# A change to a kernel

A Trainium2 kernel in raw Bass. Each change is traced through the code before it is run; then its result is given, and at the end why.

## The inputs

From the reference program:

~~~python
kernel_name = 'mk_recurrent_d1_jaxref_r8_8d5eb6'
~~~

The reference program's inputs, by name, type and shape:

~~~text
L0_attn_hidden_states: float32 [2, 1024, 512]
L0_attn_W_in: float32 [2048, 512]
L0_attn_conv_w: float32 [1024, 4]
L0_attn_conv_b: float32 [1024]
L0_attn_W_x: float32 [64, 1024]
L0_attn_W_dt: float32 [1024, 32]
L0_attn_b_dt: float32 [1024]
L0_attn_A_log: float32 [1024, 16]
L0_attn_D: float32 [1024]
L0_attn_W_out: float32 [512, 1024]
L0_ffn_gate_w: float32 [512, 8]
L0_ffn_expert_w: float32 [8, 512, 512]
~~~

## The kernel

This version passes the check below. Parts that the changes do not touch are left out, as marked.

~~~python
from contextlib import ExitStack
import concourse.bass as bass
from concourse import mybir
F32 = mybir.dt.float32
I32 = mybir.dt.int32
ALU = mybir.AluOpType
ACT = mybir.ActivationFunctionType
AX_X = mybir.AxisListType.X
P = 128
BATCH, SEQ, H = 2, 1024, 512
D_IN, N, K, R, E = 1024, 16, 4, 32, 8
TOK = BATCH * SEQ
TC = 512
NCH = TOK // TC
PER_ROW = SEQ // TC
NT = D_IN // P
HK = H // P
TT = TC // P
NG = 4
NQ = N // NG
CH = P // NG
NR = P // CH
UNITS = NR * NQ
SSM = R + 2 * N
ONES_ROW = 64
RMS_EPS, LN_EPS = 1e-6, 1e-5
LNEXP, SILU = "natural_log_exp_and_others", "silu_and_others"
TILES = NCH * NT
QUADS = NQ * TILES
RING = 4
LAST_NORMS = 12
VECTOR_TURNS = (7, 8, 9)
WARM = 26
REP = 16 * NR
RT = SEQ // P
SLOTS = 2 * RT + E - 1
ROWS = SLOTS * P
CONSTS = 2 * P + SLOTS + RT + P + BATCH * (E + 1)
POOL_QUADS = {n: (0, 1, 2) if 7 <= n < 14 else (0, 1, 2, 3) for n in range(TILES) if 2 <= n % (PER_ROW * NT) < 14}
POOL_QUADS.update({14: (2, 3), 15: (0, 1), 18: (0, 1, 2), 24: (0, 1, 2), 30: (0,)})
SLOT_STEPS = ({2: (0, 1), 3: (2, 3), 4: (4, 5), 5: (6, 7), 6: (8, 9), 7: (10, 11), 8: (12, None), 9: (13, 14), 10: (15, 16), 11: (17, 18), 12: (19, 20), 13: (21, 22)},
              {2: (None, 0), 3: (1, 2), 4: (3, 4), 5: (5, 6), 6: (7, 8), 7: (9, 10), 8: (11, 12), 9: (13, 14), 10: (15, 16), 11: (17, 18), 12: (19, 20), 13: (21, 22)})
CLEARS = {n: (4 * (n - 1), min(4 * n, SLOTS)) for n in range(1, 7)}
TAKES = [6, 7, 8, 9, 10, 11, 12, 13]
PUTS = {(0, 3): (0, 3), (1, 0): (3, 6), (1, 1): (6, 8)}
PUTS.update({(n + (n < 13), 0 if n < 13 else 3): (RT + i, RT + i + 1) for i, n in enumerate(TAKES)})
VECTOR_LOG = (0, 1, 2, 3, 4, 5, 7, 8, 10, 11, 12, 16, 17, 18, 19, 21, 23, 24, 26, 27, 28, 29, 31)
EARLY_X = {3: 1, 4: 3, 5: 5, 6: 7}
STEPS_AMONG_SCANS = (1, 3, 5, 10, 15, 19, 21, 26, 27, 29)
GATE_BEHIND = (3, 5, 9, 10, 15, 18, 19, 21, 25, 26, 27, 29, 30)
SILU_SOON = (24, 25, 26, 27, 28, 29, 30)
LATE_X = {2: 0, 3: 2, 4: 4, 5: 6}
def act_turns(k):
    return sum(j not in VECTOR_TURNS for j in range(k))
def vector_turns(k):
    return k - act_turns(k)
def pe_log(k):
    return 2 <= k < TILES and k not in VECTOR_LOG
def pe_logs(k):
    return sum(pe_log(j) for j in range(k))
def slots_at(c, t):
    return SLOT_STEPS[c // PER_ROW].get(NT * (c % PER_ROW) + t, (None, None))
def early_x(c, t):
    return EARLY_X.get(t) if c < NCH - 1 else None
def late_x(c, t):
    return LATE_X.get(t) if c < NCH - 1 else None
def split_out(c, t):
    if c % PER_ROW == 0:
        return None
    if c == NCH - 1:
        return t if t < TT else None
    return 2 * t if t < TT // 2 else None
def whole_out(c, t):
    return 2 * t + 1 if c % PER_ROW and c < NCH - 1 and t < TT // 2 else None
def pool_pairs(m):
    return sum(on_pool(k) for k in range(m))
def on_pool(m):
    return m % NQ in POOL_QUADS.get(m // NQ, ())
def dve_pairs(m):
    return m - pool_pairs(m)
def kept_states(m):
    c, rest = divmod(m, NQ * NT)
    kept = 2 * NQ * NT * ((c + 1) // 2)
    return kept + (2 * rest if c % PER_ROW < PER_ROW - 1 else 0)
def scan_moe(nc, x, wx_in, wg_in, wdt_in, wxp, wring, gate_w, means, a_log, conv_w, conv_b, d_skip,
             route_consts, bc_dram, xn_rows, xnT_rows, slot_x, slot_rows, s_rows, out):
    with ExitStack() as ctx:
        def sb(name, *shape, dtype=F32):
            return ctx.enter_context(nc.sbuf_tensor(name, [P, *shape], dtype))
        def ps(name, *shape):
            return ctx.enter_context(nc.psum_tensor(name, [P, *shape], F32))
        def sem(name):
            return ctx.enter_context(nc.semaphore(name))
# ... lines 94 to 96 left out
        rep = sb("rep", 2, NR, 2, TC)
# ... lines 98 to 112 left out
        dtu = sb("dtu", 2, TC)
        dt, u = dtu[:, 0, :], dtu[:, 1, :]
        dt_in = sb("dt_in", TC)
        x_slot = sb("x_slot", 2, H)
        xT_slot = sb("xT_slot", HK, P)
        y_slot = sb("y_slot", H)
        zeros = sb("zeros", H)
        state = sb("state", NT * UNITS)
        a_neg = sb("a_neg", NT * UNITS)
        cw, cb, dsk = sb("cw", NT * K), sb("cb", NT), sb("dsk", NT)
        ident = sb("ident", P)
        stack = sb("stack", CH)
        diag = sb("diag", P)
        rows = sb("rows", 2 * 16, dtype=I32)
        row1, row2 = rows[:, 0:16], rows[:, 16:32]
        p1, p2 = sb("p1", 16), sb("p2", 16)
        e_row = sb("e_row", BATCH * SLOTS, dtype=I32)
        w_gate = x_slot[:, 1, 0:HK * CH].rearrange("p (k e) -> p k e", k=HK)
        spare = [moe[:, i, :] for i in range(TT)]
        ident_i, stats, mv = spare[0][:, 0:P], spare[1][:, 0:96], spare[1][:, 96:128]
# ... lines 133 to 142 left out
        before, ones, slot_no = consts[:, 0:P], consts[:, P:2 * P], consts[:, 2 * P:2 * P + SLOTS]
# ... lines 144 to 148 left out
        over = spare[2][:, 256:384].rearrange("p (g j) -> p g j", j=RT)
        logit_T, past = x_slot[:, 0, :], x_slot[:, 0, 0:BATCH * SLOTS * (E - 1)].rearrange("p (b j e) -> p b j e", j=SLOTS, e=E - 1)
        x_in = rep[:, :, :, :, :].rearrange("p a r k t -> p (a r k) t")
        x_w = drive[:, 0:2, :, :].rearrange("p s r t -> p (s r) t")
        later_xnT = xy[:, 1, :, :].rearrange("p (c k) t -> p c k t", k=HK)
        sc = ps("sc_ps", NR, TC)
        y_ps, x_ps, dt_ps, f_ps = ps("y_ps", TC), ps("x_ps", TC), ps("dt_ps", TC), ps("f_ps", TC)
        pos, count = f_ps[:, 0:P], f_ps[:, P:P + BATCH * E]
# ... lines 157 to 162 left out
        def x_bank(j):
            return (x_ps[:, :], sc[:, 2, :], sc[:, 3, :])[j % 3] if j < NT else x_ps[:, :]
        def padded(j):
            if j >= NT or j % 3 == 0:
                return x_pad[:, :]
            return drive[:, 1 + j % 3, 0:2, :].rearrange("p r t -> p (r t)")[:, 0:TC + K - 1]
        def first_rows(c, i):
            return moe[:, i, :] if c < NCH - 1 else xy[:, 0, i, :]
        def staged(k, s):
            if k < RT:
                return w_ring[:, k // HK, k % HK, :] if s else w_out[:, k, :]
            return moe[:, 2 * (k % 2) + s, :]
        def out_bank(c, i):
            if c < NCH - 1:
                return x_ps[:, :] if i % 2 == 0 else f_ps[:, :]
            return (x_ps[:, :], dt_ps[:, :], f_ps[:, :], sc[:, 0, :])[i]
        def gate_bank(c, t):
            return x_ps if t == NT - 1 and c < NCH - 1 else dt_ps
        def ssm_bank(c):
            return dt_ps if c == 0 else x_ps
        def mean_bank(c):
            return x_ps if c == 0 else dt_ps
        def residual(c, i):
            return w_ring[:, 1, i, :] if c < NCH - 1 else xnT[:, 0, i, :]
        def turn_bank(k):
            return (sc[:, 0, :], sc[:, 1, :], y_ps[:, :], f_ps[:, :])[k % 4]
        def turned(k):
            c, j = divmod(k, TT)
            to = xnT[:, c, :, :] if c < 2 else later_xnT[:, c - 2, :, :]
            return to[:, :, P * j:P * (j + 1)], turn_bank(k).rearrange("p (k t) -> p k t", k=HK)
        def turns_done(eng, count):
            eng.wait_ge(tr_ev, act_turns(count))
            if vector_turns(count):
                eng.wait_ge(tr_dv, vector_turns(count))
        def xn_part(c, h):
            return xnT[:, c, h, :] if c < 2 else later_xnT[:, c - 2, h, :]
# ... lines 199 to 207 left out
        s_c = [sem(f"s_c{q}") for q in range(NQ)]
        s_rep = [[sem(f"s_rep{a}_{h}") for h in range(2)] for a in range(2)]
        s_wo = sem("s_wo")
        s_stage, s_xnT = sem("s_stage"), sem("s_xnT")
# ... lines 212 to 219 left out
        xn_ok = sem("xn_ok")
        tr_mm, tr_ev, tr_dv = sem("tr_mm"), sem("tr_ev"), sem("tr_dv")
        rs_ok = sem("rs_ok")
        lgT_mm, lgT_ok, lg_mm = sem("lgT_mm"), sem("lgT_ok"), sem("lg_mm")
# ... lines 224 to 226 left out
        zero_ok = sem("zero_ok")
        s_zero, s_xn = [sem(f"s_zero{b}") for b in range(BATCH)], sem("s_xn")
        s_take, s_scat = [sem(f"s_take{s}") for s in range(3)], [sem(f"s_scat{s}") for s in range(3)]
        s_gx = [sem(f"s_gx{s}") for s in range(2)]
# ... lines 231 to 244 left out
        relu_ok, w_ok, log_mm = sem("relu_ok"), sem("w_ok"), sem("log_mm")
        sp_ok, dt_ok, dt_cp = sem("sp_ok"), sem("dt_ok"), sem("dt_cp")
        decay_ok, drive_ok, scan_ok = sem("decay_ok"), sem("drive_ok"), sem("scan_ok")
        state_ok = sem("state_ok")
        first_half = sem("first_half")
# ... lines 250 to 260 left out
        def column(t, q, r):
            return t * UNITS + q * NR + r
        def low_done(eng, m):
            if on_pool(m):
                eng.wait_ge(pool_ok, pool_pairs(m + 1))
            else:
                eng.wait_ge(low_ok, dve_pairs(m + 1))
        def drives_done(eng, count):
            eng.wait_ge(drive_ok, count)
        def rows_put(eng, b):
            if b == 0:
                eng.wait_ge(s_scat[2], 16 * 2 * RT)
                return
            for s in range(2):
                eng.wait_ge(s_scat[s], 16 * RT)
        def rep_landed(eng, k):
            for h in range(2):
                eng.wait_ge(s_rep[k % 2][h], REP // 2 * (k // 2 + 1))
        @block.sync
        def _(sp):
# ... lines 281 to 292 left out
            def load_w_g(n):
                if n:
                    sp.wait_ge(g_mm, n)
                sp.dma_start(w_g[:, :, :], wg_in[n % NT]).then_inc(s_wg, 16)
            def load_w_x(j):
                if j > NT:
                    sp.wait_ge(x_mm, j)
                sp.dma_start(w_x[:, :, :], wx_in[j % NT]).then_inc(s_wx, 16)
# ... lines 301 to 303 left out
            def clear_slots(b, lo, hi):
                sp.dma_start(slot_x[b].rearrange("(p j) h -> p j h", p=P)[:, lo:hi, :],
                             zeros[:, :].rearrange("p (o h) -> p o h", o=1).broadcast_to([P, hi - lo, H])).then_inc(s_zero[b], 16)
            sp.wait_ge(zero_ok, 1)
            clear_slots(0, 0, SLOTS)
            for k in range(16):
                sp.wait_ge(xn_ok, k + 1)
                sp.dma_start(xn_rows[P * k:P * (k + 1), :], x_in[:, k, :]).then_inc(s_xn, 16)
            def stage_xnT():
                for c in range(2, NCH):
                    turns_done(sp, TT * (c + 1))
                    sp.dma_start(xnT_rows[c - 2], later_xnT[:, c - 2, :, :]).then_inc(s_stage, 16)
            def take_first():
                sp.dma_start(w_out[:, :, :], xn_rows[0:P * RT, :].rearrange("(k p) h -> p k h", p=P)).then_inc(s_take[2], 16)
            def take_rows(k):
                if k == RT:
                    sp.wait_ge(prob_ok, 1)
                elif k >= RT + 2:
                    sp.wait_ge(s_scat[k % 2], 32 * ((k - RT) // 2))
                for s in range(2):
                    sp.dma_start(staged(k, s), xn_rows[P * k:P * (k + 1), :]).then_inc(s_take[k % 2], 16)
            def load_slot(b, j):
                if j >= SLOTS:
                    return
                m = SLOTS * b + j
                if j == 0:
                    rows_put(sp, b)
                if m >= 2:
                    sp.wait_ge(xt_mm, m - 1)
                sp.dma_start(x_slot[:, m % 2, :], slot_x[b][P * j:P * (j + 1), :]).then_inc(s_gx[m % 2], 16)
            def load_expert(b, j):
                if j >= SLOTS:
                    return
                if j >= 2:
                    sp.wait_ge(f_mm, SLOTS * b + j - 1)
                row = sp.value_load(e_row[0:1, SLOTS * b + j:SLOTS * b + j + 1], min_val=0, max_val=P * (E - 1))
                sp.dma_start(w_ring[:, j % 2, :, :], w_rows[bass.ds(row, P), :, :]).then_inc(s_wr[j % 2], 16)
            def load_xnT(c):
                sp.wait_ge(g_mm, NT * (c - 1))
                sp.wait_ge(s_stage, 16 * (NCH - 2))
                sp.dma_start(xnT[:, c % 2, :, :], xnT_rows[c - 2]).then_inc(s_xnT, 16)
            def spread(k):
                sp.wait_ge(dt_ok, k + 1)
                sp.wait_ge(dt_cp, k + 1)
                if k >= 2:
                    sp.wait_ge(decay_ok, UNITS * (k - 1))
                    drives_done(sp, NQ * (k - 1))
                for r in range(NR):
                    rows = dtu[CH * r:CH * (r + 1), :, :].rearrange("c k (o t) -> c o (k t)", o=1)
                    sp.dma_start(rep[:, k % 2, r, :, :].rearrange("p k t -> p (k t)"),
                                 rows.broadcast_to([CH, NG, 2 * TC])).then_inc(s_rep[k % 2][r // 2], 16)
            def store_rows(c):
                sp.wait_ge(dtin_ok, c + 1)
                sp.dma_start(bc_dram[c], dt_in[R:R + 2 * N, :]).then_inc(s_bc0, 16)
            def spread_rows(c, q, k, dst, done):
                rows = bc_dram[c, k:k + N, :].rearrange("(o g q) t -> q o g t", o=1, q=NQ)[q]
                sp.dma_start(dst[:, q, :], rows.broadcast_to([CH, NG, TC])).then_inc(done[q], 16)
            def spread_b(c, q):
                if q == 0:
                    sp.wait_ge(s_bc0, 16 * (c + 1))
                if c:
                    drives_done(sp, NQ * (NT * c - 1) + q + 1)
                spread_rows(c, q, 0, b_all, s_b)
            def spread_c(c, q):
                if c:
                    m = NQ * (NT * c - 1) + q
                    low_done(sp, m)
                    sp.wait_ge(high_ok, m + 1)
                spread_rows(c, q, N, c_all, s_c)
            def store(c, i):
                k = TT * c + i
                if c < NCH - 1:
                    sp.wait_ge(o_add, k + 1)
                else:
                    sp.wait_ge(last_add, i + 1)
                sp.dma_start(out_t[k], first_rows(c, i)).then_inc(s_out[i], 16)
            def load_kept(c):
                b = c // PER_ROW
                sp.wait_ge(f_mm, SLOTS * (b + 1))
                sp.wait_ge(s_keep, 16 * TT * (b + 1))
                sp.dma_start(w_ring[:, 0, :, :], s_rows[b].rearrange("(i p) h -> p i h", p=P)).then_inc(s_s, 16)
            def load_residual(c):
                rows = x[TC * c:TC * (c + 1), :].rearrange("(i p) h -> p i h", p=P)
                if c == NCH - 1:
                    sp.wait_ge(g_mm, NT * c)
                    sp.dma_start(xnT[:, 0, :, :], rows).then_inc(s_res[c], 16)
                    return
                if c % PER_ROW:
                    sp.wait_ge(o_add, TT * c)
                sp.dma_start(w_ring[:, 1, :, :], rows).then_inc(s_res[c], 16)
            store_rows(0)
            spread_b(0, 0)
            sp.wait_ge(s_xn, 16 * 16)
            sp.wait_ge(tr_mm, 16)
            spread(0)
            spread_c(0, 0)
            for q in range(1, NQ):
                spread_b(0, q)
                spread_c(0, q)
            take_first()
            stage_xnT()
            for n in range(TILES):
                c, t = divmod(n, NT)
                b, even = c // PER_ROW, c % PER_ROW == 0
                first_slot, second_slot = slots_at(c, t)
                if n == 4:
                    rows_put(sp, 0)
                    for half in range(2):
                        sp.dma_start(w_out[:, HK * half:HK * (half + 1), :], wring[E + half]).then_inc(s_wo, 16)
                chunk_end = t == NT - 1 and c < NCH - 1
                if not even and t == NT - 2:
                    load_kept(c - 1)
                    load_residual(c - 1)
                if c == NCH - 1 and t == NT - 2:
                    load_residual(c)
                if chunk_end:
                    store_rows(c + 1)
                    for q in range(NQ - 1):
                        spread_b(c + 1, q)
                    spread_c(c + 1, 0)
                if c and t == 0:
                    spread_c(c, 2)
                    spread_c(c, 3)
                if early_x(c, t) is not None and early_x(c, t) < NT - 1:
                    load_w_x(NT * (c + 1) + early_x(c, t) + 1)
                if n + 1 < TILES:
                    spread(n + 1)
                    load_w_g(n + 1)
                if even and t == 1:
                    if c:
                        sp.wait_ge(kept_mul, TT * b)
                        load_residual(c - 1)
                    load_slot(b, 0)
                    load_expert(b, 0)
                if even and t == 2:
                    if c:
                        load_w_x(NT * (c + 1) + late_x(c, t) + 1)
                        sp.wait_ge(o_add, TT * c)
                    load_slot(b, 1)
                    load_expert(b, 1)
                if c and t == 1 and c + 1 < NCH:
                    load_xnT(c + 1)
                if n in CLEARS:
                    clear_slots(1, *CLEARS[n])
                if n in TAKES:
                    take_rows(RT + TAKES.index(n))
                if first_slot is not None:
                    load_slot(b, first_slot + 2)
                    load_expert(b, first_slot + 2)
                if chunk_end:
                    spread_b(c + 1, NQ - 1)
# ... lines 455 to 473 left out
        def _(pool):
# ... lines 475 to 479 left out
            def put_rows(lo, hi):
                for k in range(lo, hi):
                    b = k // RT
                    if k == 0:
                        pool.wait_ge(slot_ok, 1)
                    if k % RT == 0:
                        pool.wait_ge(s_zero[b], 16 * len(CLEARS) if b else 16)
                    pool.wait_ge(scaled, 2 * (k + 1))
                    for s, row in enumerate((row1, row2)):
                        pool.indirect_dma_start(slot_x[b][:, :], bass.IndirectOffsetOnAxis(ap=row[:, k:k + 1], axis=0),
                                                staged(k, s), None).then_inc(s_scat[k % 2 if b else 2], 16)
# ... lines 491 to 503 left out
            def add_second(c):
                b = c // PER_ROW
                for i in range(TT):
                    pool.wait_ge(s_pair[c % 2][i], 16 * (2 * (c // 2) + 1))
                    pool.indirect_dma_start(first_rows(c, i), None, slot_rows[b][:, :],
                                            bass.IndirectOffsetOnAxis(ap=row2[:, TT * c + i:TT * c + i + 1], axis=0),
                                            compute_op=ALU.add).then_inc(s_pair[c % 2][i], 16)
            def drives(m):
# ... lines 512 to 519 left out
                if t == 0:
                    pool.wait_ge(s_b[q], 16 * (c + 1))
                pool.tensor_tensor(drive[:, m % RING, :, :], rep[:, n % 2, :, 1, :],
                                   b_all[:, q:q + 1, :].broadcast_to([P, NR, TC]), ALU.mult).then_inc(drive_ok, 1)
            def low_products(m):
                n, q = divmod(m, NQ)
                if not on_pool(m):
                    return
                c, t = divmod(n, NT)
                pool.wait_ge(scan_ok, NR * m + 2)
                if c % PER_ROW < PER_ROW - 1:
                    pool.wait_ge(state_ok, kept_states(m) + 1)
                if t == 0:
                    pool.wait_ge(s_c[q], 16 * (c + 1))
                pool.tensor_tensor(drive[:, m % RING, 0:2, :], drive[:, m % RING, 0:2, :],
                                   c_all[:, q:q + 1, :].broadcast_to([P, 2, TC]), ALU.mult).then_inc(pool_ok, 1)
            def multiply_kept(c, lo, hi):
                b = c // PER_ROW
                pool.wait_ge(s_s, 16 * (b + 1))
                for i in range(lo, hi):
                    pool.wait_ge(moe_ok, TT * c + i + 1)
                    pool.tensor_tensor(moe[:, i, :], w_ring[:, 0, i, :], moe[:, i, :], ALU.mult).then_inc(kept_mul, 1)
            def add_residual(c, i):
                b = c // PER_ROW
                if c % PER_ROW:
                    pool.wait_ge(o_mul, TT * b + i + 1)
                else:
                    pool.wait_ge(kept_mul, TT * b + i + 1)
                pool.wait_ge(s_res[c], 16)
                pool.tensor_tensor(moe[:, i, :], moe[:, i, :], residual(c, i), ALU.add).then_inc(o_add, 1)
# ... lines 550 to 557 left out
            for h in range(2):
                pool.wait_ge(s_rep[0][h], REP // 2)
                pool.tensor_tensor(drive[:, 0, 2 * h:2 * h + 2, :], rep[:, 0, 2 * h:2 * h + 2, 1, :],
                                   b_all[:, 0:1, :].broadcast_to([P, 2, TC]), ALU.mult).then_inc(drive_ok if h else first_half, 1)
            drives(1)
            for n in range(TILES):
# ... lines 564 to 608 left out
        def _(act):
# ... lines 610 to 613 left out
            def link(ins):
                links[0] += 1
                ins.then_inc(act_link, 1)
                act.wait_ge(act_link, links[0])
            def copy_transposed(tiles):
                for k in tiles:
                    act.wait_ge(tr_mm, k + 1)
                    act.copy(*turned(k)).then_inc(tr_ev, 1)
            def copy_x(j):
                c, t = divmod(j, NT)
                kept = j - 2 if j < NT else j
                if kept > 0:
                    act.wait_ge(conv_ok, kept)
                    act.wait_ge(halo_ok, kept)
                pad = halo[:, t, :] if c % PER_ROW else no_halo[:, :]
                act.activation(padded(j)[:, 0:K - 1], pad, ACT.Copy).then_inc(pad_ok, 1)
                act.wait_ge(x_mm, j + 1)
                act.copy(padded(j)[:, K - 1:], x_bank(j)).then_inc(x_ev, 1)
                act.wait_ge(pad_ok, j + 1)
                act.wait_ge(x_ev, j + 1)
                act.activation(x_bank(j), padded(j)[:, 0:TC], ACT.Identity, scale=cw[:, t * K:t * K + 1],
                               bias=cb[:, t:t + 1]).then_inc(tap_ok, 1)
                act.activation(halo[:, t, :], padded(j)[:, TC:TC + K - 1], ACT.Copy).then_inc(halo_ok, 1)
            def silu_x(j):
                c, t = divmod(j, NT)
                act.wait_ge(conv_ok, j + 1)
                act.activation(xy[:, c % 2, t, :], xy[:, c % 2, t, :], ACT.Silu).then_inc(x_ok, 1)
# ... lines 641 to 661 left out
            def exponent(k):
                act.wait_ge(dt_mm, k + 1)
                if k:
                    act.wait_ge(dt_ok, k)
                act.activation(t_e[:, :], dt_ps[:, :], ACT.Abs).then_inc(abs_ok, 1)
                act.wait_ge(abs_ok, k + 1)
                act.activation(t_e[:, :], t_e[:, :], ACT.Exp, scale=-1.0).then_inc(exp_ok, 1)
                if pe_log(k):
                    act.activation(dt_ps[:, :], dt_ps[:, :], ACT.Relu).then_inc(relu_ok, 1)
            def logarithm(k):
                act.wait_ge(exp_ok, k + 1)
                act.activation(t_w[:, :], t_e[:, :], ACT.Identity, bias=1.0).then_inc(w_ok, 1)
                act.activation(t_l[:, :], t_e[:, :], ACT.Ln, bias=1.0).then_inc(ln_ok, 1)
                if pe_log(k):
                    act.wait_ge(w_ok, k + 1 + pe_logs(k))
                    act.activation(t_w[:, :], t_w[:, :], ACT.Identity, scale=-1.0, bias=1.0).then_inc(w_ok, 1)
            def softplus(k):
                exponent(k)
                logarithm(k)
            def keep_dt(k):
                act.wait_ge(dt_ok, k + 1)
                if k:
                    rep_landed(act, k - 1)
                act.copy(dt, dt_ps[:, :]).then_inc(dt_cp, 1)
            def keep_states(m, h):
                n, q = divmod(m, NQ)
                c, t = divmod(n, NT)
                if c % PER_ROW == PER_ROW - 1:
                    return
                lo = column(t, q, 2 * h)
                if h == 0 and on_pool(m):
                    last = drive[:, m % RING, 0:2, TC - 1]
                else:
                    last = sc[:, 2 * h:2 * h + 2, TC - 1]
                act.activation(state[:, lo:lo + 2], last, ACT.Copy).then_inc(state_ok, 1)
            def decays(m, h):
                n, q = divmod(m, NQ)
                if n >= TILES:
                    return
                t = n % NT
                if m:
                    if h:
                        act.wait_ge(high_ok, m)
                    elif on_pool(m - 1):
                        act.wait_ge(scan_ok, NR * (m - 1) + 2)
                    else:
                        act.wait_ge(low_ok, dve_pairs(m))
                    keep_states(m - 1, h)
                    if (m - 1) // (NQ * NT) % PER_ROW < PER_ROW - 1:
                        act.wait_ge(state_ok, kept_states(m - 1) + h + 1)
                if q == 0:
                    act.wait_ge(s_rep[n % 2][h], REP // 2 * (n // 2 + 1))
                for r in (2 * h, 2 * h + 1):
                    lo = column(t, q, r)
                    act.activation(sc[:, r, :], rep[:, n % 2, r, 0, :], ACT.Exp,
                                   scale=a_neg[:, lo:lo + 1]).then_inc(decay_ok, 1)
            def copy_slot_T(b, j):
                if j is None:
                    return
                m = SLOTS * b + j
                act.wait_ge(xt_mm, m + 1)
                if m:
                    act.wait_ge(f_mm, m)
                act.copy(xT_slot[:, :, :], f_ps[:, :].rearrange("p (k t) -> p k t", k=HK)).then_inc(xt_ev, 1)
            def copy_slot_y(b, j):
                if j is None:
                    return
                m = SLOTS * b + j
                act.wait_ge(f_mm, m + 1)
                if m:
                    act.wait_ge(s_ys, 16 * m)
                act.copy(y_slot[:, :], f_ps[:, :]).then_inc(f_ev, 1)
            def store_slot(b, j):
                if j is None:
                    return
                m = SLOTS * b + j
                act.wait_ge(f_ev, m + 1)
                act.dma_start(slot_rows[b][P * j:P * (j + 1), :], y_slot[:, :]).then_inc(s_ys, 16)
            def copy_out(c, i):
                act.wait_ge(o_mm, TT * c + i + 1)
                k = TT * (c // PER_ROW) + i
                if k:
                    act.wait_ge(s_keep, 16 * k)
                else:
                    act.wait_ge(s_zero[0], 16)
                    act.wait_ge(s_zero[1], 16 * len(CLEARS))
                act.copy(zeros[:, :], x_ps[:, :]).then_inc(s_ev, 1)
            def store_out(c, i):
                b = c // PER_ROW
                act.wait_ge(s_ev, TT * b + i + 1)
                act.dma_start(s_rows[b][P * i:P * (i + 1), :], zeros[:, :]).then_inc(s_keep, 16)
            def diagonal(n):
                if n:
                    act.wait_ge(skip_mm, n)
                act.activation(diag[:, :], ident[:, :], ACT.Copy, scale=dsk[:, n % NT:n % NT + 1]).then_inc(diag_ok, 1)
            def silu_gate(n):
                c, t = divmod(n, NT)
                act.wait_ge(g_mm, n + 1)
                if n:
                    act.wait_ge(gated, n)
                act.activation(gate[:, :], gate_bank(c, t)[:, :], ACT.Silu).then_inc(g_ok, 1)
            def scale_rows(lo, hi):
                for k in range(lo, hi):
                    if k == 0:
                        act.wait_ge(prob_ok, 1)
                    if k < RT:
                        act.wait_ge(s_take[2], 16)
                    else:
                        act.wait_ge(s_take[k % 2], 32 * ((k - RT) // 2 + 1))
                    for s, prob in ((1, p2), (0, p1)):
                        act.activation(staged(k, s), staged(k, 0 if k < RT else s), ACT.Copy,
                                       scale=prob[:, k:k + 1]).then_inc(scaled, 1)
            def silu_moe(c, lo, hi):
                for i in range(lo, hi):
                    act.wait_ge(s_pair[c % 2][i], 32 * (c // 2 + 1))
                rows = moe[:, lo:hi, :] if c < NCH - 1 else xy[:, 0, lo:hi, :]
                act.activation(rows, rows, ACT.Silu).then_inc(moe_ok, hi - lo)
            def rms(c):
                act.wait_ge(ssm_mm, c + 1)
                if c:
                    act.wait_ge(dt_ok, NT * c)
                act.activation(t_e[0:SSM, :], ssm_bank(c)[0:SSM, :], ACT.Square).then_inc(sq_ok, 1)
            def rms_root(c):
                act.wait_ge(mean_mm, c + 1)
                link(act.activation(t_w[0:SSM, :], mean_bank(c)[0:SSM, :], ACT.Ln, bias=eps[0:SSM, 0:1]))
                act.activation(t_w[0:SSM, :], t_w[0:SSM, :], ACT.Exp, scale=-0.5).then_inc(ssm_r, 1)
            rms(0)
            act.preload_act_table_set(LNEXP)
            rms_root(0)
            copy_transposed(range(10, 16))
            softplus(0)
            act.wait_ge(lgT_mm, 1)
            act.copy(logit_T[:, :], f_ps[:, :]).then_inc(lgT_ok, 1)
            keep_dt(0)
            softplus(1)
            act.wait_ge(a_ok, 1)
            decays(0, 0)
            decays(0, 1)
            act.wait_ge(lg_d, 1)
            act.activation(weight, weight, ACT.Exp).then_inc(lg_e, 1)
            for n in range(TILES):
                c, t = divmod(n, NT)
                m = NQ * n
                b, even = c // PER_ROW, c % PER_ROW == 0
                first_slot, second_slot = slots_at(c, t)
                left_slot = slots_at((n - 1) // NT, (n - 1) % NT)[1] if n else None
                early, late, left = early_x(c, t), late_x(c, t), late_x(c, t - 1)
                chunk_end = t == NT - 1 and c < NCH - 1
                rms_tile = t == NT - 2 and c < NCH - 1
                if n:
                    decays(m, 1)
                if chunk_end:
                    softplus(n + 1)
                elif t < NT - 1:
                    keep_dt(n + 1)
                copy_slot_y(b, left_slot)
                diagonal(n)
                store_slot(b, left_slot)
                decays(m + 1, 0)
                if t and whole_out(c, t - 1) is not None:
                    copy_out(c - 1, whole_out(c, t - 1))
                    store_out(c - 1, whole_out(c, t - 1))
                if chunk_end:
                    keep_dt(n + 1)
                if early is not None:
                    copy_x(NT * (c + 1) + early)
                decays(m + 1, 1)
                copy_slot_T(b, first_slot)
                if n in SILU_SOON:
                    act.preload_act_table_set(SILU)
                    silu_gate(n)
                    act.preload_act_table_set(LNEXP)
                decays(m + 2, 0)
                if n not in SILU_SOON:
                    act.preload_act_table_set(SILU)
                    if left is not None:
                        silu_x(NT * (c + 1) + left)
                    if early is not None:
                        silu_x(NT * (c + 1) + early)
                    silu_gate(n)
                    if (c and even and t == 1) or (not even and t == NT - 1):
                        silu_moe(c - 1, 0, TT)
                    act.preload_act_table_set(LNEXP)
                decays(m + 2, 1)
                copy_slot_y(b, first_slot)
                store_slot(b, first_slot)
                if n == 0:
                    scale_rows(0, 2)
                decays(m + 3, 0)
# ... lines 851 to 874 left out
        def _(dve):
            links = [0]
            def link(ins):
                links[0] += 1
                ins.then_inc(dve_link, 1)
                dve.wait_ge(dve_link, links[0])
            def newton(v, r, t):
                link(dve.tensor_tensor(t, v, r, ALU.mult))
                link(dve.tensor_tensor(t, t, r, ALU.mult))
                link(dve.tensor_scalar(t, t, -0.5, 1.5, ALU.mult, ALU.add))
                link(dve.tensor_tensor(r, r, t, ALU.mult))
# ... lines 886 to 889 left out
            def spreads(g):
                if g:
                    dve.wait_ge(s_x[g], 16 * TT)
                for k in range(g * TT, (g + 1) * TT):
                    if g == 0:
                        dve.wait_ge(s_x0[k], 16)
                    dve.bn_stats(stats[:, k, :], x_in[:, k, :]).then_inc(dve_link, 1)
                    links[0] += 1
            def variances(lo, hi):
                dve.wait_ge(dve_link, links[0])
                for k in range(lo, hi):
                    dve.bn_aggr(mv[:, k, :], stats[:, k, :]).then_inc(dve_link, 1)
                    links[0] += 1
                dve.wait_ge(dve_link, links[0])
                dve.tensor_scalar(nv[:, lo:hi], mv[:, lo:hi, 1], LN_EPS, None, ALU.add).then_inc(ln_v, 1)
            def normalise(tiles):
                for k in tiles:
                    dve.tensor_scalar(x_in[:, k, :], x_in[:, k, :], mv[:, k, 0:1], nr[:, k:k + 1],
                                      ALU.subtract, ALU.mult).then_inc(xn_ok, 1)
            def roots(count, lo, hi):
                dve.wait_ge(ln_r, count)
                newton(nv[:, lo:hi], nr[:, lo:hi], nt_[:, lo:hi])
# ... lines 912 to 915 left out
            dve.wait_ge(id_ok, 1)
            link(dve.tensor_reduce(stack[:, :], ident[:, :].rearrange("p (c g) -> p c g", g=NG), AX_X, ALU.add))
            dve.sem_inc(stack_ok, 1)
            per_chunk, per_row, by_expert = "p (c j) e -> p c j e", "p (b j) e -> p b j e", "p (b e j) -> p b j e"
            def route_ranks():
                dve.wait_ge(lg_mm, 1)
                link(dve.tensor_copy(logit[:, :, :].rearrange(per_chunk, j=TT),
                                     y_ps[:, :].rearrange("p (j c f) -> p c j f", c=NCH, f=CH)[:, :, :, 0:E]))
                dve.tensor_reduce(m1, logit[:, :, :], AX_X, ALU.max).then_inc(dve_link, 1)
                dve.tensor_tensor(beats, logit[:, :, :].rearrange("p t (o e) -> p t o e", o=1).broadcast_to([P, 16, E, E]),
                                  logit[:, :, :].rearrange("p t (f o) -> p t f o", o=1).broadcast_to([P, 16, E, E]),
                                  ALU.is_ge).then_inc(dve_link, 1)
                links[0] += 2
                dve.wait_ge(dve_link, links[0])
                for f in range(E - 1):
                    dve.tensor_tensor(beats[:, :, f, f + 1:], logit[:, :, f + 1:],
                                      logit[:, :, f:f + 1].broadcast_to([P, 16, E - 1 - f]), ALU.is_gt).then_inc(dve_link, 1)
                    links[0] += 1
                dve.wait_ge(dve_link, links[0])
# ... lines 935 to 941 left out
                dve.tensor_tensor(weight.rearrange(by_expert, e=E, j=RT), logit[:, :, :].rearrange(per_row, j=RT),
                                  m1.rearrange("p (b j o) -> p b j o", b=BATCH, o=1).broadcast_to([P, BATCH, RT, E]),
                                  ALU.subtract).then_inc(lg_d, 1)
                link(dve.tensor_tensor(second, both, first, ALU.subtract))
            def route_rows():
                dve.wait_ge(pos_mm, 1)
                link(dve.memset(tiles[:, :, 0:1], 0.0))
                link(dve.tensor_tensor(over, count.rearrange("p (g o) -> p g o", o=1).broadcast_to([P, BATCH * E, RT]),
                                       steps.rearrange("p (o j) -> p o j", o=1).broadcast_to([P, BATCH * E, RT]), ALU.is_gt))
                link(dve.tensor_reduce(tiles[:, :, 1:], over.rearrange("p (b e) j -> p b e j", e=E), AX_X, ALU.add))
                for to in (tile0, tile1):
# ... lines 953 to 956 left out
                for b in range(BATCH):
                    part = pos.rearrange("p (b e j) -> p b e j", e=E, j=RT)[:, b, :, :]
                    link(dve.tensor_tensor(row_of.rearrange("p (b e j) -> p b e j", e=E, j=RT)[:, b, :, :], part,
                                           tile0[:, b, 0:E].rearrange("p (e o) -> p e o", o=1).broadcast_to([P, E, RT]), ALU.add))
                    dve.tensor_tensor(past[:, b, :, :], tile1[:, b:b + 1, 1:E].broadcast_to([P, SLOTS, E - 1]),
                                      slot_no.rearrange("p (j o) -> p j o", o=1).broadcast_to([P, SLOTS, E - 1]),
                                      ALU.is_le).then_inc(dve_link, 1)
                    links[0] += 1
                dve.wait_ge(dve_link, links[0])
                link(dve.tensor_tensor(sel, picks, row_of.rearrange("p (o s) -> p o s", o=1).broadcast_to([P, 2, P]), ALU.mult))
                dve.tensor_reduce(row_ps.rearrange("p (g j) -> p g j", j=RT), sel.rearrange("p k (b e j) -> p (k b) j e", b=BATCH, j=RT), AX_X, ALU.add).then_inc(dve_link, 1)
                dve.tensor_reduce(e_no, past.rearrange("p b j e -> p (b j) e"), AX_X, ALU.add).then_inc(dve_link, 1)
                links[0] += 2
                dve.wait_ge(dve_link, links[0])
                dve.tensor_scalar(rows[:, :], row_ps, float(P), None, ALU.mult).then_inc(dve_link, 1)
                dve.tensor_scalar(e_row[:, :], e_no, float(P), None, ALU.mult).then_inc(dve_link, 1)
                links[0] += 2
                dve.wait_ge(dve_link, links[0])
                dve.sem_inc(slot_ok, 1)
            def route_weights():
                dve.wait_ge(lg_e, 1)
                link(dve.tensor_tensor(sel, picks, weight.rearrange("p (o s) -> p o s", o=1).broadcast_to([P, 2, P]), ALU.mult))
                link(dve.tensor_reduce(e_both.rearrange("p k (b j) -> p (k b) j", j=RT), sel.rearrange("p k (b e j) -> p (k b) j e", b=BATCH, j=RT),
                                       AX_X, ALU.add))
                link(dve.tensor_reduce(r1, e_both.rearrange("p k t -> p t k"), AX_X, ALU.add))
                link(dve.reciprocal(r1, r1))
                link(dve.tensor_tensor(p1[:, :], e1, r1, ALU.mult))
                dve.tensor_tensor(p2[:, :], e2, r1, ALU.mult).then_inc(prob_ok, 1)
# ... lines 985 to 998 left out
            def convolve(j):
                for k in range(1, K):
                    tap(j, k)
# ... lines 1002 to 1016 left out
            for k in VECTOR_TURNS:
                dve.wait_ge(tr_mm, k + 1)
                dve.tensor_copy(*turned(k)).then_inc(tr_dv, 1)
            def times_x(k):
                c, t = divmod(k, NT)
                if pe_log(k):
                    dve.wait_ge(log_mm, pe_logs(k + 1))
                else:
                    dve.wait_ge(sp_ok, k + 1 - pe_logs(k))
                dve.wait_ge(x_ok, k + 1)
                if k:
                    rep_landed(dve, k - 1)
                dve.tensor_tensor(u, dt_ps[:, :], xy[:, c % 2, t, :], ALU.mult).then_inc(dt_ok, 1)
            def larger_part(k):
                dve.wait_ge(ln_ok, k + 1)
                dve.scalar_tensor_tensor(out=dt_ps[:, :], in0=dt_ps[:, :], scalar=0.0, in1=t_e[:, :],
                                         op0=ALU.max, op1=ALU.add).then_inc(part_ok, 1)
            def less_rounding(k):
                dve.wait_ge(part_ok, 2 * (k - pe_logs(k)) + 1)
                dve.scalar_tensor_tensor(out=dt_ps[:, :], in0=t_w[:, :], scalar=-1.0, in1=dt_ps[:, :],
                                         op0=ALU.add, op1=ALU.subtract).then_inc(part_ok, 1)
            def plus_log(k):
                dve.wait_ge(part_ok, 2 * (k - pe_logs(k)) + 2)
                dve.tensor_tensor(dt_ps[:, :], t_l[:, :], dt_ps[:, :], ALU.subtract).then_inc(sp_ok, 1)
            def step_sizes(k):
                larger_part(k)
                less_rounding(k)
                plus_log(k)
                times_x(k)
            def scan(m, r):
# ... lines 1047 to 1050 left out
                elif m == 0 or r == 0:
                    drives_done(dve, m + 1)
                follows = c % PER_ROW > 0
                if follows:
                    dve.wait_ge(state_ok, kept_states(m - NQ * NT) + r // 2 + 1)
                lo = column(t, q, r)
                to = drive[:, m % RING, r, :] if r < 2 and on_pool(m) else sc[:, r, :]
                dve.wait_ge(decay_ok, NR * m + r + 1)
                dve.tensor_tensor_scan(to, sc[:, r, :], drive[:, m % RING, r, :],
                                       state[:, lo:lo + 1] if follows else 0.0,
                                       ALU.mult, ALU.add).then_inc(scan_ok, 1)
            def products(m, h):
                n, q = divmod(m, NQ)
                c, t = divmod(n, NT)
                dve.wait_ge(scan_ok, NR * m + 2 * h + 2)
                if t == 0:
                    dve.wait_ge(s_c[q], 16 * (c + 1))
                dve.tensor_tensor(drive[:, m % RING, 2 * h:2 * h + 2, :], sc[:, 2 * h:2 * h + 2, :],
                                  c_all[:, q:q + 1, :].broadcast_to([P, 2, TC]),
                                  ALU.mult).then_inc(high_ok if h else low_ok, 1)
            def low_product(m):
                if not on_pool(m):
                    products(m, 0)
            def gate_tile(n):
                c, t = divmod(n, NT)
                dve.wait_ge(sum_ok, NQ * (n + 1))
                dve.wait_ge(g_ok, n + 1)
                dve.tensor_tensor(xy[:, c % 2, t, :], y_ps[:, :], gate[:, :], ALU.mult).then_inc(gated, 1)
            def out_tile(c, i):
                k = TT * c + i
                dve.wait_ge(o_mm, k + 1)
                dve.wait_ge(moe_ok, k + 1)
                dve.tensor_tensor(first_rows(c, i), out_bank(c, i), first_rows(c, i), ALU.mult).then_inc(o_mul, 1)
            def add_residual_last(i):
                c = NCH - 1
                dve.wait_ge(o_mul, TT * (c // PER_ROW) + i + 1)
                dve.wait_ge(s_res[c], 16)
                dve.tensor_tensor(first_rows(c, i), first_rows(c, i), residual(c, i), ALU.add).then_inc(last_add, 1)
            def rms(c):
                dve.wait_ge(ssm_r, c + 1)
                r, mean, tmp = t_w[0:SSM, :], mean_bank(c)[0:SSM, :], t_l[0:SSM, :]
                link(dve.scalar_tensor_tensor(out=mean, in0=mean, scalar=RMS_EPS, in1=r, op0=ALU.add, op1=ALU.mult))
                link(dve.tensor_tensor(mean, mean, r, ALU.mult))
                link(dve.scalar_tensor_tensor(out=tmp, in0=mean, scalar=-3.0, in1=r, op0=ALU.add, op1=ALU.mult))
                if c:
                    dve.wait_ge(s_bc0, 16 * c)
                    dve.wait_ge(dt_mm, NT * c)
                dve.scalar_tensor_tensor(out=dt_in[0:SSM, :], in0=tmp, scalar=-0.5, in1=ssm_bank(c)[0:SSM, :],
                                         op0=ALU.mult, op1=ALU.mult).then_inc(dtin_ok, 1)
# ... lines 1100 to 1203 left out
        def _(pe):
            pe.wait_ge(id_ok, 1)
            def transposes(tiles):
                for k in tiles:
                    pe.wait_ge(xn_ok, k + 1)
                    if k >= 4:
                        turns_done(pe, k - 3)
                    for h in range(HK):
                        last = pe.transpose(turn_bank(k)[:, P * h:P * (h + 1)], x_in[:, k, P * h:P * (h + 1)],
                                            ident[:, :])
                    last.then_inc(tr_mm, 1)
            def router_logits():
                for h in range(HK):
                    for c in range(NCH):
                        last = pe.matmul(f_ps[CH * c:CH * (c + 1), :], w_gate[:, h, :],
                                         xn_part(c, h), start=(h == 0), stop=(h == HK - 1))
                last.then_inc(lgT_mm, 1)
            def turn_logits():
                pe.wait_ge(lgT_ok, 1)
                for j in range(TT):
                    last = pe.transpose(y_ps[:, P * j:P * (j + 1)], logit_T[:, P * j:P * (j + 1)], ident[:, :])
                last.then_inc(lg_mm, 1)
            def count_pairs():
                pe.wait_ge(pick_ok, 1)
                pe.matmul(pos, before, both, start=True, stop=False)
                pe.matmul(pos, ones, so_far, start=False, stop=True)
                pe.matmul(count, ones, so_far.rearrange("p (g j) -> p g j", j=RT)[:, :, RT - 1],
                          start=True, stop=True).then_inc(pos_mm, 1)
            def project_x(j, w):
                c, t = divmod(j, NT)
                for h in range(HK):
                    last = pe.matmul(x_bank(j), w(h), xnT[:, c % 2, h, :],
                                     start=(h == 0), stop=(h == HK - 1))
                last.then_inc(x_mm, 1)
# ... lines 1238 to 1252 left out
            def add_ssm(c, t):
                pe.wait_ge(x_ok, NT * c + t + 1)
                mm = pe.matmul(ssm_bank(c)[0:SSM, :], w_ssm[:, t, :], xy[:, c % 2, t, :], start=(t == 0), stop=(t == NT - 1))
                if t == NT - 1:
                    mm.then_inc(ssm_mm, 1)
            def means_of(c):
                pe.wait_ge(sq_ok, c + 1)
                pe.wait_ge(x_ok, NT * (c + 1))
                pe.matmul(mean_bank(c)[0:SSM, :], mean_w[0:SSM, :], t_e[0:SSM, :], start=True, stop=True).then_inc(mean_mm, 1)
            def step_sizes(k):
                c, t = divmod(k, NT)
                if t == 0:
                    pe.wait_ge(dtin_ok, c + 1)
                if k:
                    pe.wait_ge(dt_ok, k)
                    pe.wait_ge(dt_cp, k)
                if k >= 2:
                    pe.wait_ge(g_ok, k - 1)
                pe.wait_ge(s_wdt, 16)
                pe.matmul(dt_ps[:, :], w_dt[:, t, :], dt_in[:, :], start=True, stop=True).then_inc(dt_mm, 1)
            def add_log(k):
                if not pe_log(k):
                    return
                pe.wait_ge(ln_ok, k + 1)
                pe.wait_ge(w_ok, k + 1 + pe_logs(k + 1))
                pe.wait_ge(relu_ok, pe_logs(k + 1))
                pe.matmul(dt_ps[:, :], ident[:, :], t_e[:, :], start=False, stop=False, skip_group_check=True)
                pe.matmul(dt_ps[:, :], ident[:, :], t_w[:, :], start=False, stop=False, skip_group_check=True)
                pe.matmul(dt_ps[:, :], ident[:, :], t_l[:, :], start=False, stop=True, skip_group_check=True).then_inc(log_mm, 1)
            def gate_in(n):
# ... lines 1283 to 1288 left out
                else:
                    pe.wait_ge(dt_ok, min(n + 2, TILES))
                    pe.wait_ge(dt_cp, min(n + 2, TILES))
                for h in range(HK):
                    mm = pe.matmul(gate_bank(c, t)[:, :], w_g[:, h, :], xnT[:, c % 2, h, :],
                                   start=(h == 0), stop=(h == HK - 1))
                mm.then_inc(g_mm, 1)
            def turn_slot(b, j):
                if j is None:
                    return
                m = SLOTS * b + j
                pe.wait_ge(s_gx[m % 2], 16 * (m // 2 + 1))
                if m:
                    pe.wait_ge(f_ev, m)
                if b and j == 0:
                    pe.wait_ge(o_mul, TT * b)
                for h in range(HK):
                    last = pe.transpose(f_ps[:, P * h:P * (h + 1)], x_slot[:, m % 2, P * h:P * (h + 1)], ident[:, :])
                last.then_inc(xt_mm, 1)
            def expert(b, j):
                if j is None:
                    return
                m = SLOTS * b + j
                loads = ((SLOTS + 1) // 2 if j % 2 == 0 else SLOTS // 2) * b + j // 2 + 1
                pe.wait_ge(s_wr[j % 2], 16 * loads)
                pe.wait_ge(xt_ev, m + 1)
                for h in range(HK):
                    last = pe.matmul(f_ps[:, :], xT_slot[:, h, :], w_ring[:, j % 2, h, :],
                                     start=(h == 0), stop=(h == HK - 1))
                last.then_inc(f_mm, 1)
            def skip(n):
                c, t = divmod(n, NT)
                pe.wait_ge(diag_ok, n + 1)
                if n:
                    pe.wait_ge(gated, n)
                pe.matmul(y_ps[:, :], diag[:, :], xy[:, c % 2, t, :], start=True, stop=False).then_inc(skip_mm, 1)
            def sums(m):
                low_done(pe, m)
                pe.wait_ge(high_ok, m + 1)
                for r in range(NR):
                    last = pe.matmul(y_ps[CH * r:CH * (r + 1), :], stack[:, :], drive[:, m % RING, r, :],
                                     start=False, stop=(m % NQ == NQ - 1))
                last.then_inc(sum_ok, 1)
# ... lines 1332 to 1461 left out
def kernel(**inputs):
# ... lines 1463 to 1503 left out
    aps = [nc.dram_tensor(k, a.shape, I32 if a.dtype == np.int32 else F32, kind="ExternalInput").ap()
           for k, a in arrays.items()]
    bc = nc.dram_tensor("bc_rows", (NCH, 2 * N, TC), F32, kind="Internal").ap()
    xn_rows = nc.dram_tensor("xn_rows", (TOK, H), F32, kind="Internal").ap()
    xnT_rows = nc.dram_tensor("xnT_rows", (NCH - 2, P, HK, TC), F32, kind="Internal").ap()
    slot_x = [nc.dram_tensor(f"slot_x{b}", (ROWS, H), F32, kind="Internal").ap() for b in range(BATCH)]
    slot_rows = [nc.dram_tensor(f"slot_rows{b}", (ROWS, H), F32, kind="Internal").ap() for b in range(BATCH)]
    s_rows = [nc.dram_tensor(f"s_rows{b}", (TC, H), F32, kind="Internal").ap() for b in range(BATCH)]
    out = nc.dram_tensor("out", (TOK, H), F32, kind="ExternalOutput").ap()
# ... lines 1513 to 1516 left out
~~~

## The check

Each version is built for the chip and then run in the instruction-level simulator with its race detector on. The run must end, and the outputs must be finite and agree with the reference within bounds. A version can fail by a data race, a semaphore race, a deadlock, NaN or inf, wrong values, a read of memory that it has not written, or a refusal by the build. The simulator fills memory that was never written with NaN and refuses most reads of bytes that still belong to an earlier tile.

## Change 1, to the kernel above

~~~diff
--- before.py
+++ after.py
@@ -342,16 +342,6 @@
                 sp.wait_ge(g_mm, NT * (c - 1))
                 sp.wait_ge(s_stage, 16 * (NCH - 2))
                 sp.dma_start(xnT[:, c % 2, :, :], xnT_rows[c - 2]).then_inc(s_xnT, 16)
-            def spread(k):
-                sp.wait_ge(dt_ok, k + 1)
-                sp.wait_ge(dt_cp, k + 1)
-                if k >= 2:
-                    sp.wait_ge(decay_ok, UNITS * (k - 1))
-                    drives_done(sp, NQ * (k - 1))
-                for r in range(NR):
-                    rows = dtu[CH * r:CH * (r + 1), :, :].rearrange("c k (o t) -> c o (k t)", o=1)
-                    sp.dma_start(rep[:, k % 2, r, :, :].rearrange("p k t -> p (k t)"),
-                                 rows.broadcast_to([CH, NG, 2 * TC])).then_inc(s_rep[k % 2][r // 2], 16)
             def store_rows(c):
                 sp.wait_ge(dtin_ok, c + 1)
                 sp.dma_start(bc_dram[c], dt_in[R:R + 2 * N, :]).then_inc(s_bc0, 16)
@@ -395,7 +385,6 @@
             spread_b(0, 0)
             sp.wait_ge(s_xn, 16 * 16)
             sp.wait_ge(tr_mm, 16)
-            spread(0)
             spread_c(0, 0)
             for q in range(1, NQ):
                 spread_b(0, q)
@@ -427,7 +416,6 @@
                 if early_x(c, t) is not None and early_x(c, t) < NT - 1:
                     load_w_x(NT * (c + 1) + early_x(c, t) + 1)
                 if n + 1 < TILES:
-                    spread(n + 1)
                     load_w_g(n + 1)
                 if even and t == 1:
                     if c:
@@ -750,6 +738,16 @@
                 b = c // PER_ROW
                 act.wait_ge(s_ev, TT * b + i + 1)
                 act.dma_start(s_rows[b][P * i:P * (i + 1), :], zeros[:, :]).then_inc(s_keep, 16)
+            def spread(k):
+                act.wait_ge(dt_ok, k + 1)
+                act.wait_ge(dt_cp, k + 1)
+                if k >= 2:
+                    act.wait_ge(decay_ok, UNITS * (k - 1))
+                    drives_done(act, NQ * (k - 1))
+                for r in range(NR):
+                    rows = dtu[CH * r:CH * (r + 1), :, :].rearrange("c k (o t) -> c o (k t)", o=1)
+                    act.dma_start(rep[:, k % 2, r, :, :].rearrange("p k t -> p (k t)"),
+                                 rows.broadcast_to([CH, NG, 2 * TC])).then_inc(s_rep[k % 2][r // 2], 16)
             def diagonal(n):
                 if n:
                     act.wait_ge(skip_mm, n)
@@ -793,6 +791,7 @@
             act.wait_ge(lgT_mm, 1)
             act.copy(logit_T[:, :], f_ps[:, :]).then_inc(lgT_ok, 1)
             keep_dt(0)
+            spread(0)
             softplus(1)
             act.wait_ge(a_ok, 1)
             decays(0, 0)
@@ -816,6 +815,8 @@
                     keep_dt(n + 1)
                 copy_slot_y(b, left_slot)
                 diagonal(n)
+                if t < NT - 1:
+                    spread(n + 1)
                 store_slot(b, left_slot)
                 decays(m + 1, 0)
                 if t and whole_out(c, t - 1) is not None:
@@ -823,6 +824,7 @@
                     store_out(c - 1, whole_out(c, t - 1))
                 if chunk_end:
                     keep_dt(n + 1)
+                    spread(n + 1)
                 if early is not None:
                     copy_x(NT * (c + 1) + early)
                 decays(m + 1, 1)
~~~

### Trace

1. The diff, in order.
- SP loses `def spread(k)`: source `dtu`, destination `rep[:, k % 2]`, waits on `dt_ok`, `dt_cp`, `decay_ok`, `drive_ok`, increments of `s_rep`.
- SP prologue loses `spread(0)`, after `sp.wait_ge(s_xn, 16 * 16)` and `sp.wait_ge(tr_mm, 16)`.
- SP loop loses `spread(n + 1)` before `load_w_g(n + 1)`.
- ACT gains `spread` with the same internal waits.
- ACT prologue calls `spread(0)` after `keep_dt(0)`.
- ACT loop calls `spread(n + 1)` after `diagonal(n)` when `t < NT - 1`, or after `keep_dt(n + 1)` at a chunk end.

2. Names and legality. `drives_done` is defined at block level and takes the engine. `act.dma_start` already appears in `store_slot`; the copy is SBUF to SBUF without cast or transpose. The Trainium skill's DMA page allows plain DMAs from ACT. Shapes are unchanged, so legality closes here.

3. Does ACT wait for something it must itself issue later? At n=0, `keep_dt(1)` needs `rep_landed(0)`, and `spread(0)` was issued earlier on ACT. `spread(1)` then needs `dt_ok` 2, already required by `keep_dt(1)`, and `dt_cp` 2 from that copy. At n=1, `spread(2)` needs `decay_ok` 16 and `drive_ok` 4. `decays(4, 1)` came before it and waited for `high_ok` 4, hence for the scans of quad 3 and their drive. At n=30, `spread(31)` needs `decay_ok` 480 and `drive_ok` 120; `decays(120, 1)` has waited for `high_ok` 120. At a chunk end, n=7, `keep_dt(8)` precedes `spread(8)`, and tile 7's first decays precede both. At n=31 neither call runs. No cycle appears.

4. Are the semaphore counts intact? Each spread makes four DMAs, two on each `s_rep[k % 2][h]`, 32 per half; `REP // 2` is 32. The next spread into the same half still waits for the decays and drives that consumed the previous one. These counts close.

5. What does SP lose as a gate in the loop? `load_w_g(n + 1)` keeps `g_mm`; `load_slot` keeps `rows_put` and `xt_mm`; `load_expert` keeps `f_mm`; `take_rows` keeps `prob_ok` or `s_scat`; `load_xnT` keeps `g_mm` and `s_stage`. The printed destinations have their own guards.

6. What does `spread(0)` overwrite? `x_in = rep[:, :, :, :, :].rearrange("p a r k t -> p (a r k) t")` is the same memory. `rep` has 2·4·2 = 16 rows of 512, so `rep[:, 0]` is `x_in` rows 0 to 7, and `rep[:, 1]` rows 8 to 15. Readers of the normalised rows are PE's transposes and SP's 16 stores, `sp.dma_start(xn_rows[...], x_in[:, k, :]).then_inc(s_xn, 16)`.

7. Are the transposes still ordered first? `copy_transposed(range(10, 16))` ends with `act.wait_ge(tr_mm, 16)` on ACT before `spread(0)`. PE waited for `xn_ok` 16, which also covers the normalisation writes. This half is closed.

8. Are the stores' reads still ordered first? Their completion is known from `s_xn` reaching 256. Formerly SP waited for that before issuing `spread(0)`. ACT's prologue shows `tr_mm`, `lgT_mm`, `dt_ok` and `dt_cp`, but no `s_xn`. `dt_ok` 1 comes from `times_x(0)`, fed by the softplus, `x_ok`, `dtin_ok` and the RMS; that chain uses projections and weights and does not need `xn_rows`. `prob_ok` and `slot_ok` are not waited for here, nor do their printed chains need the stores.

9. Could queue order supply it? SP issues the stores once `xn_ok` arrives, which says they may start, not that they have read their source. ACT issues on another row. The Trainium skill's DMA page states that nothing orders DMAs across the 16 engines and that the completion semaphore is the ordering available. So the write of `rep[:, 0]` and the store reads of `x_in` rows 0 to 7 are unordered. `spread(1)` on rows 8 to 15 has the same gap: its waits on `dt_ok` and `dt_cp`, and those of `keep_dt(1)` on `dt_ok` and `s_rep`, add no `s_xn`.

10. Left out in part are `gather_first`, `next_x` and some prologue lines; a hidden wait for `s_xn` in them cannot be assumed.

11. Weighing: steps 3 to 5 show neither a cycle nor a count fault. The moved DMA left behind `s_xn` ≥ 256, a printed wait that ends the stores' reads of the aliased buffer. Timing may let the stores finish first, so wrong values are less likely than an ordering report. The forecast is a data race on `rep`/`x_in` at `spread(0)`.

Verdict before the run: it fails with a data race (chance of passing: 13 in 100).

### Result

The version failed with a data race.

~~~text
RaceCondition: Single-core race (core 0)
WRITE(rep) without proper synchronization with prior op READ(rep) that updates s_xn to 16, but this WRITE only waited on s_xn >= 0. Both are SDMA packets (numbered per (queue, engine) ring, over the whole run, in the order their producers registered them): prior is packets on HWDGE queue of SP (qSPDynamicHW) engines 0,1,2,3,4,5,6,7,8,9,10,11,12,13,14,15 (#27 on engine 0); current is packets on HWDGE queue of Activation (qActDynamicHW) engines 0,1,2,3,4,5,6,7,8,9,10,11,12,13,14,15 (#2 on engine 0): different DMA queues, and nothing but a waited semaphore orders packets across queues. Remedy: wa [cut]
Prior Instruction I-81 :  SP DMACopy wait:S[xn_ok]>=1 out=[dt.float32@xn_rows_set:[[512, 128], [1, 512]]] in=[dt.float32@rep_set:[[8192, 128], [1, 512]]] queue=qSPDynamicHW mode=Copy oob_is_err=True cce_op=AluOpType.bypass single_packet=False ant_dge_precooked=True  update:S[s_xn]+=16
Current Instruction I-2214 : ACT DMACopy wait:S[dt_cp]>=1 out=[dt.float32@rep_set:[[8192, 128], [1, 1], [1, 1024]]] in=[dt.float32@dtu_set:[[1024, 32], [0, 4], [1, 1024]]] queue=qActDynamicHW mode=Copy oob_is_err=True cce_op=AluOpType.bypass single_packet=False ant_dge_precooked=False  update:S[s_rep0_0]+=16
~~~

## Trying a fix

Step 8 found this fault. I-81 is the first SP store, reading `x_in` row 0 and raising `s_xn` to 16; I-2214 is ACT's `spread(0)`, r=0, raising `s_rep0_0` with `s_xn` known only as 0. The repair needs all sixteen stores, 256, awaited on ACT; step 9's `spread(1)` follows.

~~~diff
--- before.py
+++ after.py
@@ -792,4 +792,5 @@
             act.copy(logit_T[:, :], f_ps[:, :]).then_inc(lgT_ok, 1)
             keep_dt(0)
+            act.wait_ge(s_xn, 16 * 16)
             spread(0)
             softplus(1)
~~~

A wait for 256 before `spread(0)` puts every store's read before both first overwrites of `rep`, since ACT issues `spread(1)` later. SP issues the stores before `store_rows(0)` and needs only `zero_ok` and `xn_ok` in the printed lines, so no cycle appears. SP keeps its own wait for `take_first`. The remaining risk is that SP's lost `dt_ok` and `dt_cp` waits guarded a left-out alias of `c_all` or `w_out`. Chance of passing: 77 in 100.

The patched version passed the check.

The run bears out the cause. The one wait stands before both first overwrites, `spread(0)` and `spread(1)`; a wait before `spread(1)` alone was not tried. The move to ACT stays whole. On ACT, `softplus(1)` now stands behind the sixteen stores as well. The first decays stood behind them before the change too, because they wait on `s_rep[0]`, which `spread(0)` raises, and SP issued `spread(0)` only after its wait on `s_xn`. The feared left-out alias of `c_all` or `w_out` did not show; the patched version was not run on a chip.

## Why change 1 failed

Within one ring, that is one queue of one DMA engine, a later packet's write comes after an earlier packet's read. Across queues no such order holds, and a DMA's reads are known to be over for work ordered after a wait on its full completion count. Before the change, SP's `sp.wait_ge(s_xn, 16 * 16)` stood ahead of `spread(0)` in the same program and gave that order.

The Trainium skill's DMA page gives the completion semaphore as the ordering available, so a chip has the same hazard: `xn_rows` could receive spread data. Whether timing would show it was not run.

The trace in hindsight. The forecast was right in kind and place. Steps 6 and 8 decide the case, and both hold. Step 10 sets aside the left-out ACT lines; the message settles that doubt, because the write had waited on `s_xn` >= 0 alone. Step 9 also names `spread(1)` on rows 8 to 15. The message does not report it, and the patched version covers it, since the wait for 256 stands before `spread(0)` and so before `spread(1)`. Step 7 also holds: the printed `act.wait_ge(tr_mm, k + 1)` reaches 16, so the transposes needed no new wait.

To carry over. When a DMA is moved to another engine's queue, list the waits that stood before its old call as well as those inside its function, and check each for earlier reads or writes of the DMA's bytes, under any alias, that it was ending.
